# A change to a kernel

A Trainium2 kernel in raw Bass. Each change is traced through the code before it is run; then its result is given, and at the end why.

## The inputs

From the reference program:

~~~python
kernel_name = 'mk_gnn_resnorm_d4_gnn_r16_7f1e6d'
~~~

The reference program's inputs, by name, type and shape:

~~~text
x: float32 [3125, 256]
src: int32 [103125]
dst: int32 [103125]
edge_type_32: int32 [103125]
edge_weight: float32 [103125]
edge_weight1: float32 [103125, 1]
node_vec: float32 [3125]
L0_gnn_Wq: float32 [256, 256]
L0_gnn_bq: float32 [256]
L0_gnn_Wk: float32 [256, 256]
L0_gnn_bk: float32 [256]
L0_gnn_Wv: float32 [256, 256]
L0_gnn_bv: float32 [256]
L0_gnn_Wskip: float32 [256, 256]
L0_gnn_bskip: float32 [256]
L0_gnn_gamma: float32 [256]
L0_gnn_beta: float32 [256]
L1_gnn_bases: float32 [8, 256, 256]
L1_gnn_w_comp: float32 [32, 8]
L2_gnn_fc1_w: float32 [256, 256]
L2_gnn_attn_l1: float32 [8, 32]
L2_gnn_attn_r1: float32 [8, 32]
L2_gnn_bias1: float32 [256]
L2_gnn_fc2_w: float32 [256, 256]
L2_gnn_attn_l2: float32 [1, 256]
L2_gnn_attn_r2: float32 [1, 256]
L2_gnn_bias2: float32 [256]
L2_gnn_wb0: float32 [256, 256]
L2_gnn_bb0: float32 [256]
L2_gnn_wb1: float32 [256, 512]
L2_gnn_bb1: float32 [256]
L3_gnn_gat_w: float32 [256, 256]
L3_gnn_gat_a_src: float32 [4, 64]
L3_gnn_gat_a_tgt: float32 [4, 64]
L3_gnn_gat_b: float32 [256]
L3_gnn_ln_local_g: float32 [256]
L3_gnn_ln_local_b: float32 [256]
L3_gnn_ln_global_g: float32 [256]
L3_gnn_ln_global_b: float32 [256]
L3_gnn_ln2_g: float32 [256]
L3_gnn_ln2_b: float32 [256]
L3_gnn_in_proj_w: float32 [512, 256]
L3_gnn_conv_w: float32 [256, 4]
L3_gnn_conv_b: float32 [256]
L3_gnn_x_proj_w: float32 [48, 256]
L3_gnn_dt_proj_w: float32 [256, 16]
L3_gnn_dt_proj_b: float32 [256]
L3_gnn_A_log: float32 [256, 16]
L3_gnn_D_param: float32 [256]
L3_gnn_out_proj_w: float32 [256, 256]
L3_gnn_wl: float32 [256, 256]
L3_gnn_wg: float32 [256, 256]
L3_gnn_ff1_w: float32 [512, 256]
L3_gnn_ff1_b: float32 [512]
L3_gnn_ff2_w: float32 [256, 512]
L3_gnn_ff2_b: float32 [256]
~~~

## The kernel

This version passes the check below. Parts that the changes do not touch are left out, as marked.

~~~python
from contextlib import ExitStack
import concourse.bass as bass
from concourse import mybir
F32 = mybir.dt.float32
I32 = mybir.dt.int32
BF16 = mybir.dt.bfloat16
ALU = mybir.AluOpType
ACT = mybir.ActivationFunctionType
X = mybir.AxisListType.X
P = 128
N = 3125
E = 103125
F = 256
T = (N + P - 1) // P
NP = T * P
RELS = 32
BASES = 8
EP = 125
EC = E // EP
HIST_HI, HIST_LO = 50, 64
HB = 32
# ... lines 22 to 27 stand in the diff
META = WORDS * S
CHUNKS_MAX = 2 * ((E + E // P + (RUN - 1) * T) // RUN + T + 1)
FAR = 1.0e6
LOW = -1.0e30
EPS = 1e-5
assert E == EP * EC and HIST_HI * HIST_LO == NP and EC_PAD % (2 * HB) == 0
class Steps:
    def __init__(self, eng, sem, base=0):
        self.eng, self.sem, self.base, self.n = eng, sem, base, 0
    def add(self, ins):
        ins.then_inc(self.sem, 1)
        self.n += 1
    def wait(self):
        self.eng.wait_ge(self.sem, self.base + self.n)
    def do(self, ins):
        self.add(ins)
        self.wait()
# ... lines 45 to 48 left out
def rows_of(vec):
    return vec.rearrange("(a f) -> a f", a=1)
def on_all(vec, n=P):
    return rows_of(vec).to_broadcast([n, vec.shape[0]])
def prime(pool, dr, spare, sem):
    pool.dma_start(spare[:], dr["info"][0:1, :]).then_inc(sem, 16)
def tile_loop(nc, eng, first, end):
    return nc.Fori(first, end, engines=(eng.engine,), head_slot={eng.engine: 0})
def finish(nc, sems):
    nc.clear_and_free_semaphores(sems)
    nc.all_engine_barrier()
def count_edges(nc, io, dr, runs, runs_stored):
    with ExitStack() as ctx:
        def sb(name, shape, dt=F32):
            return ctx.enter_context(nc.sbuf_tensor(name, shape, dt))
        names = ["e_pads", "e_loaded", "e_iota", "e_steps", "e_casts", "e_hot0", "e_hot1", "e_summed0", "e_summed1",
                 "e_zeroed", "e_hist", "e_counts", "e_packed", "e_runs", "e_stored"]
        sems = {n[2:]: nc.alloc_semaphore(n) for n in names}
        hot, summed = [sems["hot0"], sems["hot1"]], [sems["summed0"], sems["summed1"]]
        W = EC + RUN
        HALF = EC // 2
        dst = sb("e_dst", [EP, EC_PAD], I32)
        src = sb("e_src", [EP, W], I32)
# ... lines 72 to 77 left out
        iota = sb("e_io", [EP, HIST_LO], BF16)
        ones_at = {k: [sb(f"e_hot{k}{b}", [EP, HB, HIST_HI if k[1] == "h" else HIST_LO], BF16) for b in range(2)]
                   for k in parts}
        zero = sb("e_zero", [EP, HIST_LO], BF16)
        counts = sb("e_counts_sb", [HIST_HI, 2, HIST_LO])
        ps = ctx.enter_context(nc.psum_tensor("e_ps", [HIST_HI, 2, 512], F32))
        block = ctx.enter_context(nc.Block())
        @block.sync
        def _(sp):
            sp.wait_ge(sems["pads"], 3)
            sp.dma_start(dst[:, 0:EC], io["dst"].rearrange("(p c) -> p c", p=EP)).then_inc(sems["loaded"], 16)
            for tile, name in ((src, "src"), (rel, "edge_type_32"), (nrm, "edge_weight1")):
                flat = io[name] if name != "edge_weight1" else io[name].rearrange("e a -> (e a)")
                rows = flat.rearrange("(p c) -> p c", p=EP)
                sp.dma_start(tile[:, 0:EC], rows).then_inc(sems["loaded"], 16)
                sp.dma_start(tile[0:EP - 1, EC:W], rows[1:EP, 0:RUN]).then_inc(sems["loaded"], 16)
            sp.wait_ge(sems["runs"], 2 * RUN)
# ... lines 95 to 98 left out
                sp.dma_start(dr[name].rearrange("(h l) -> h l", h=HIST_HI), counts[:, k, :]).then_inc(sems["stored"], 16)
            sp.wait_ge(sems["stored"], 16 * 2)
        @block.gpsimd
        def _(pool):
            nc.gpsimd.memset(src[:, EC:W], 0).then_inc(sems["pads"], 1)
            nc.gpsimd.memset(rel[:, EC:W], 0).then_inc(sems["pads"], 1)
            nc.gpsimd.memset(nrm[:, EC:W], 0.0).then_inc(sems["pads"], 1)
            nc.gpsimd.iota(iota_i[:], [[1, HIST_LO]], base=0, channel_multiplier=0).then_inc(sems["iota"], 1)
        @block.vector
        def _(v):
            st = Steps(v, sems["steps"])
# ... lines 110 to 112 left out
            v.wait_ge(sems["iota"], 1)
            st.do(nc.vector.tensor_copy(iota[:], iota_i[:]))
            v.wait_ge(sems["loaded"], 16 * 7)
# ... lines 116 to 138 left out
            act.wait_ge(sems["loaded"], 16 * 7)
# ... lines 140 to 142 left out
                nc.scalar.activation(runs[:, 0:HALF, s], packed[:, s:s + HALF], ACT.Copy).then_inc(sems["runs"], 1)
                nc.scalar.activation(runs[:, 0:HALF, RUN + s].bitcast(F32), nrm[:, s:s + HALF],
                                     ACT.Copy).then_inc(sems["runs"], 1)
            for s in range(RUN):
                nc.scalar.activation(runs[:, HALF:EC, s], packed[:, HALF + s:EC + s], ACT.Copy).then_inc(sems["runs"], 1)
                nc.scalar.activation(runs[:, HALF:EC, RUN + s].bitcast(F32), nrm[:, HALF + s:EC + s],
                                     ACT.Copy).then_inc(sems["runs"], 1)
            act.wait_ge(sems["runs"], 4 * RUN)
# ... lines 151 to 156 left out
            pe.wait_ge(sems["steps"], 1)
# ... lines 158 to 171 left out
def order_nodes(nc, io, dr, runs_stored):
    with ExitStack() as ctx:
        def sb(name, shape, dt=F32):
            return ctx.enter_context(nc.sbuf_tensor(name, shape, dt))
        names = ["n_pad", "n_degrees", "n_loaded", "n_iota", "n_steps", "n_starts", "n_stored", "n_reloaded", "n_keys",
                 "n_keys_stored", "n_info", "n_scattered", "n_limits", "n_signs", "n_placed"]
        sems = {n[2:]: nc.alloc_semaphore(n) for n in names}
        deg_all = sb("n_degall", [P, NP])
        junk = sb("n_junk", [P, NP], BF16)
        row = sb("n_row", [1, NP])
        cum = sb("n_cum", [1, NP])
        zero = sb("n_zero", [1, NP])
        deg, start, key, nv = (sb("n_" + k, [P, T]) for k in ("deg", "start", "key", "nv"))
        node_i = sb("n_nodei", [P, T], I32)
        sign, signs = [sb(f"n_sign{k}", [P, NP], BF16) for k in range(2)], sb("n_signs", [P, T, 2])
        at_least, above, total = sb("n_atleast", [P, T]), sb("n_above", [P, T]), sb("n_total", [P, 1])
        place = sb("n_place", [P, T], I32)
        info = sb("n_infosb", [P, T, 4], I32)
# ... lines 190 to 192 left out
        block = ctx.enter_context(nc.Block())
        by_col = "(t p) -> p t"
        whole = (T - 1) * P
# ... lines 196 to 206 left out
                sp.wait_ge(sems["pad"], 1)
# ... lines 208 to 214 left out
                sp.wait_ge(sems["stored"], 16)
# ... lines 216 to 219 left out
        def _(pool):
            nc.gpsimd.memset(nv[:], 1.0e30).then_inc(sems["pad"], 1)
            nc.gpsimd.iota(lane_i[:], [[0, 1]], base=0, channel_multiplier=1).then_inc(sems["iota"], 1)
            nc.gpsimd.iota(col_i[:], [[1, P]], base=0, channel_multiplier=0).then_inc(sems["iota"], 1)
            nc.gpsimd.iota(node_i[:], [[P, T]], base=0, channel_multiplier=1).then_inc(sems["iota"], 1)
            pool.wait_ge(sems["info"], 4)
            for t in range(T):
                pool.wait_ge(sems["placed"], t + 1)
                pool.indirect_dma_start(out=dr["info"], in_=info[:, t, :], in_offset=None,
                                        out_offset=bass.IndirectOffsetOnAxis(ap=place[:, t:t + 1], axis=0)
                                        ).then_inc(sems["scattered"], 16)
            pool.wait_ge(sems["scattered"], 16 * T)
        @block.vector
        def _(v):
            st = Steps(v, sems["steps"])
            v.wait_ge(sems["iota"], 3)
# ... lines 236 to 243 left out
            v.wait_ge(sems["loaded"], 16 * 4)
# ... lines 245 to 247 left out
            def others(t):
                own = deg[:, t:t + 1]
                lo, hi = t * P, (t + 1) * P
# ... lines 251 to 266 left out
            def rank(t):
# ... lines 268 to 274 left out
                else:
                    others(t)
                    st.wait()
                    st.do(v.tensor_reduce(total[:], cnt[:, 0:4], X, ALU.add))
                    v.tensor_copy(place[:, t:t + 1], total[:]).then_inc(sems["placed"], 1)
# ... lines 280 to 282 left out
            v.tensor_copy(info[:, :, 0], node_i[:]).then_inc(sems["info"], 1)
            v.wait_ge(sems["reloaded"], 16)
            v.tensor_copy(info[:, :, 1], start[:]).then_inc(sems["info"], 1)
            v.tensor_copy(info[:, :, 2], deg[:]).then_inc(sems["info"], 1)
            v.wait_ge(sems["keys"], 1)
            v.tensor_copy(info[:, :, 3].bitcast(F32), key[:]).then_inc(sems["info"], 1)
# ... lines 289 to 291 left out
        def _(act):
            act.wait_ge(sems["degrees"], 32)
            act.wait_ge(sems["limits"], 2)
            for t in range(T):
                if by_act(t):
                    turn = acts(t) // 2
                    if turn > 1:
                        act.wait_ge(sems["signs"], 2 * turn - 2)
                    for k, (lo, hi, limit) in enumerate(((0, t * P, at_least), ((t + 1) * P, NP, above))):
                        if lo < hi:
# ... lines 302 to 312 stand in the diff
        per_i = sb("f_per", [1, 3, T], I32)
# ... lines 314 to 319 stand in the diff
        block = ctx.enter_context(nc.Block())
        @block.sync
        def _(sp):
            with nc.allow_non_contiguous_dma(reason="records of four words"):
                sp.dma_start(kp["info"][:], dr["info"].rearrange("(t p) w -> p t w", p=P)).then_inc(sems["loaded"], 16)
                sp.dma_start(first[:], dr["info"].rearrange("(t p) w -> p w t", p=P)[0:1, 2, :]
                             ).then_inc(sems["loaded"], 16)
            sp.wait_ge(sems["loaded"], 32)
        @block.gpsimd
        def _(pool):
            nc.gpsimd.iota(i1[:], [[1, P]], base=0, channel_multiplier=0).then_inc(sems["iota"], 1)
            nc.gpsimd.iota(i2[:], [[0, 1]], base=0, channel_multiplier=1).then_inc(sems["iota"], 1)
            nc.gpsimd.iota(i3[:], [[1, S]], base=0, channel_multiplier=0).then_inc(sems["iota"], 1)
# ... lines 333 to 348 stand in the diff
            st.add(v.tensor_copy(tile_no[:], tile_i[:]))
            st.add(v.tensor_copy(f1[:], i1[:]))
            st.add(v.tensor_copy(f2[:], i2[:]))
            st.add(v.tensor_copy(kp["slot_no"][:], i3[:]))
            st.wait()
            st.add(v.tensor_scalar(kp["ident"][:], f1[:], f2[:], None, ALU.is_equal))
            v.wait_ge(sems["loaded"], 32)
            st.do(v.tensor_copy(kp["deg"][:], kp["info"][:, :, 2]))
            st.add(v.tensor_scalar(kp["has_edges"][:], kp["deg"][:], 1.0, None, ALU.min))
            st.do(v.tensor_scalar(kp["inv_deg"][:], kp["deg"][:], 1.0, None, ALU.max))
# ... lines 359 to 362 left out
            st.do(v.tensor_scalar(per[:, 0, :], per_i[:, 0, :], 2.0, None, ALU.max))
            st.do(v.tensor_scalar(per[:, 1, :], per[:, 0, :], 1.0, None, ALU.add))
            st.do(v.tensor_copy(per_i[:, 1, :], per[:, 1, :]))
            st.do(v.tensor_scalar(per_i[:, 1, :], per_i[:, 1, :], 1, None, ALU.logical_shift_right))
            st.do(v.tensor_copy(per[:, 1, :], per_i[:, 1, :]))
            st.do(v.tensor_tensor(per[:, 2, :], per[:, 0, :], per[:, 1, :], ALU.subtract))
# ... lines 369 to 519 stand in the diff
    return ins
def product(pe, out, lhs_t, weight, bias=None, ones=None, start=True, stop=True):
    parts = lhs_t.shape[1]
    for k in range(parts):
        ins = pe.matmul(out, lhs_t[:, k, :], weight[:, k, :], start=start and k == 0,
                        stop=stop and bias is None and k == parts - 1)
    if bias is not None:
        ins = pe.matmul(out, ones, bias, start=False, stop=stop)
    return ins
def halves(w):
    return w.rearrange("(k p) o -> p k o", p=P)
def normal_stats(v, st, sems, small, src):
# ... lines 532 to 535 left out
def normal_apply(v, st, sems, small, out, src, n, gain=None, offset=None):
# ... lines 537 to 547 left out
def tile_of(buf, t):
    if isinstance(t, int):
        return buf[:, t, :]
    return buf[:, bass.ds(t, 1), :].rearrange("p a f -> p (a f)")
# ... lines 552 to 556 left out
PRODUCTS = {
# ... lines 558 to 560 left out
}
VECTORS = {
    "conv": ["L0_gnn_gamma", "L0_gnn_beta"],
    "gat1": ["L2_gnn_bias1", "L2_gnn_attn_l2", "L2_gnn_attn_r2"],
    "gat2": ["L2_gnn_bias2", "L3_gnn_gat_a_src", "L3_gnn_gat_a_tgt"],
# ... lines 566 to 572 stand in the diff
    def __init__(self, eng, kp, t):
        def read(row, at, least, most):
            return eng.value_load(kp["sched"][0:1, row, bass.ds(at, 1)], min_val=least, max_val=most)
        code = read(CODE, t, 0, (CHUNKS_MAX // 2 << TAIL_BITS) + T)
        count = read(COUNT, t, 2, E // S + 2)
        self.before, self.pairs = code >> TAIL_BITS, count >> 1
# ... lines 579 to 586 left out
FIRST_BUF, SECOND = 3, 4
# ... lines 588 to 619 left out
def visit(eng, kp, t, chunk, in_first=None):
# ... lines 621 to 634 left out
def edge_layer(nc, io, dr, kp, layer):
    cfg = LAYERS[layer]
    H, width, values, table = cfg["heads"], cfg["width"], cfg["values"], dr[cfg["table"]]
    D = F // H
    nxt, handed = NEXT.get(layer), HANDED.get(layer)
    weights, biases = PRODUCTS[layer]
    scans = layer == "gat2"
    with ExitStack() as ctx:
        def sb(name, shape, dt=F32):
            return ctx.enter_context(nc.sbuf_tensor(f"{layer}_{name}", shape, dt))
# ... lines 645 to 651 left out
        begun, zeroed, folded = sem("begun"), sem("zeroed"), sem("folded")
        pace, steps, logits_ready, probs_ready = sem("pace"), sem("steps"), sem("logits_ready"), sem("probs_ready")
        loaded, rows_ready, written, xt_ready = sem("loaded"), sem("rows_ready"), sem("written"), sem("xt_ready")
        turned, made, pre_gelu, gelu_done = sem("turned"), sem("made"), sem("pre_gelu"), sem("gelu_done")
        new_x, ended, summed, added = sem("new_x"), sem("ended"), sem("summed"), sem("added")
        sems = {"stats": sem("stats"), "variance": sem("variance"), "root": sem("root")}
        index = [sb(f"index{b}", [P, S], I32) for b in range(3)]
# ... lines 659 to 679 left out
        HN = nxt[1] if nxt else 0
        wide = F + 2 * HN
        wt = {n: sb("w_" + n, [P, 2, wide if nxt and n == nxt[2] else F]) for n in weights}
        bias = {n: sb("b_" + n, [1, F]) for n in biases}
        xt, ht = sb("xt", [P, 2, P]), sb("ht", [P, 2, P])
        stage = sb("stage", [P, F + HN])
        node = sb("node", [P, 2], I32)
        banks = [ctx.enter_context(nc.psum_tensor(f"{layer}_ps{k}", [P, 512], F32)) for k in range(5 if nxt else 2)]
# ... lines 688 to 693 left out
        block = ctx.enter_context(nc.Block())
# ... lines 695 to 753 left out
        def _(v):
            PER, PRO, END, TILE, START = kp["counts"][layer]
# ... lines 756 to 848 left out
                st.add(v.tensor_copy(node[:, 0:1], kp["info"][:, bass.ds(t, 1), 0]))
                st.add(v.tensor_copy(node[:, 1:2], kp["info"][:, bass.ds(t, 1), 3]))
# ... lines 851 to 872 left out
                    st.do(v.scalar_tensor_tensor(out[:], ps[0][:, 0:F], kp["inv_deg"][:, bass.ds(t, 1)], out[:],
                                                 ALU.mult, ALU.add))
# ... lines 875 to 1025 left out
def layer_norm(v, st, sems, small, out, src, gain=None, offset=None):
# ... lines 1027 to 1029 left out
def relation_layer(nc, io, dr, kp):
    J, C = P // S, 2 * S
    HN, wide = 8, F + 16
    with ExitStack() as ctx:
        def sb(name, shape, dt=F32):
            return ctx.enter_context(nc.sbuf_tensor("rel_" + name, shape, dt))
# ... lines 1036 to 1042 left out
        loaded, iota_made, zeroed, cleared = sem("loaded"), sem("iota"), sem("zeroed"), sem("cleared")
# ... lines 1044 to 1046 left out
        taken, summed, steps, folded = sem("taken"), sem("summed"), sem("steps"), sem("folded")
        new_x, turned, xt_ready, made = sem("new_x"), sem("turned"), sem("xt_ready"), sem("made")
        rows_ready, written, pace, pace_pe = sem("rows_ready"), sem("written"), sem("pace"), sem("pace_pe")
        sems = {"stats": sem("stats"), "variance": sem("variance"), "root": sem("root")}
        bases = sb("bases", [P, BASES, 2, F])
        comp = sb("comp", [P, 4 * BASES])
        record, words = sb("record", [C, J, 3 * S]), sb("words", [C, 3, P])
        coming, norm = sb("coming", [P, C], I32), sb("norm", [P, C])
        hot, hot_t = sb("hot", [P, C, RELS]), sb("hott", [P, 4, P])
        index = [sb(f"index{b}", [P, S], I32) for b in range(3)]
# ... lines 1057 to 1063 left out
        left, right = sb("left", [P, F]), sb("right", [P, F])
        fc1 = sb("fc1", [P, 2, wide])
        xt, stage, node = sb("xt", [P, 2, P]), sb("stage", [P, F + HN]), sb("node", [P, 2], I32)
# ... lines 1067 to 1069 left out
        bank = [ctx.enter_context(nc.psum_tensor(f"rel_ps{k}", [P, 512], F32)) for k in range(8)]
# ... lines 1071 to 1075 left out
        ps_t = ps_end[:, 0:F].rearrange("p (k c) -> p k c", k=2)
        as_heads = "p (h d) -> p h d"
        LOADS = 4 + BASES + 4
        START, END = 13, 12
        block = ctx.enter_context(nc.Block())
# ... lines 1081 to 1178 left out
                    st.add(v.tensor_copy(mine[:, 0:1], kp["info"][:, bass.ds(t, 1), 3].bitcast(F32)))
                    st.do(v.tensor_copy(mine[:, 1:2], kp["info"][:, bass.ds(t, 1), 0]))
# ... lines 1181 to 1187 left out
                    st.do(v.tensor_tensor(kp["info"][:, bass.ds(t, 1), 3], tally[:, 0:1], tally[:, 1:2], ALU.subtract))
# ... lines 1189 to 1400 left out
def attend_and_scan(nc, io, dr, kp):
    H, D, NS, R = 4, F // 4, 16, 16
    width = F + H
    with ExitStack() as ctx:
        def sb(name, shape, dt=F32):
            return ctx.enter_context(nc.sbuf_tensor("m_" + name, shape, dt))
# ... lines 1407 to 1524 left out
            def project(t):
                pe.wait_ge(sems["rows"], t * 16 + 16)
                transposed(pe, ps_t, xs, kp["ident"][:]).then_inc(sems["turned"], 1)
                pe.wait_ge(sems["xt"], t + 1)
                for m in range(4):
                    for k in range(2):
                        ins = pe.matmul(ps_xz[:, m, :], w_in[:, k, m * P:(m + 1) * P], xst[:, k, :], start=k == 0,
                                        stop=k == 1)
                ins.then_inc(sems["xz"], 1)
# ... lines 1534 to 1594 left out
            def turn(t):
                act.wait_ge(sems["turned"], t + 1)
                act.activation(xst[:], ps_t, ACT.Copy).then_inc(sems["xt"], 1)
# ... lines 1598 to 1649 left out
        def _(v):
            START, PER, CONV = 38, 40, 11
            G_PER, G_PRO, G_END = 11, 3, 2
# ... lines 1653 to 1843 left out
def join(nc, io, dr, kp, result):
    B = 5
    assert T % B == 0 and (B * P) % 2 == 0
    W = B * P // 2
    with ExitStack() as ctx:
        def sb(name, shape, dt=F32):
            return ctx.enter_context(nc.sbuf_tensor("j_" + name, shape, dt))
# ... lines 1851 to 1867 left out
        region = [ctx.enter_context(nc.psum_tensor(f"j_ps{k}", [P, 6, F], F32)) for k in range(2)]
# ... lines 1869 to 1872 left out
        def _(sp):
            for n in vectors:
                sp.dma_start(vec[n][:], on_all(io["L3_gnn_" + n])).then_inc(sems["loaded"], 16)
            with nc.allow_non_contiguous_dma(reason="one word per hidden unit"):
                sp.dma_start(b1[:], io["L3_gnn_ff1_b"].rearrange("(m p) -> p m", p=P)).then_inc(sems["loaded"], 16)
            for dst, src in ((wl, halves(io["wl"])), (wg, halves(io["wg"])), (w1, halves(io["ff1"])),
                             (w2, halves(io["ff2"])), (b2, rows_of(io["L3_gnn_ff2_b"]))):
                sp.dma_start(dst[:], src).then_inc(sems["loaded"], 16)
# ... lines 1881 to 1903 left out
            def turn(dst, src):
                for j in range(B):
                    for k in range(2):
                        ins = pe.transpose(dst[:, j, k * P:(k + 1) * P], src[:, j, k * P:(k + 1) * P], ident)
                ins.then_inc(sems["turned"], 1)
# ... lines 1909 to 1966 left out
        def _(v):
            BEFORE, PER = 4, 81
# ... lines 1969 to 2003 left out
            with tile_loop(nc, v, 0, T // B) as i:
# ... lines 2005 to 2022 left out
                v.tensor_tensor(h[:], u[:], ha[:], ALU.add).then_inc(sems["turn"], 1)
# ... lines 2024 to 2027 left out
                v.wait_ge(sems["written"], i * (16 * B) + 16)
                st.add(v.tensor_copy(node[:], kp["info"][:, tiles, 0]))
                normalise(st, i, 4, o, h, done="out_ready")
                assert st.n == PER, st.n
    finish(nc, [sems[n] for n in names])
def network(nc, io, result):
    def scratch(name, shape, dt=F32):
        return nc.dram_tensor("scratch_" + name, shape, dt).ap()
# ... lines 2036 to 2042 stand in the diff
        "scan_y": scratch("scan_y", (NP, F)), "bc": scratch("bc", (32, P)),
    }
    with ExitStack() as ctx:
        runs = ctx.enter_context(nc.sbuf_tensor("e_runs_sb", [EP, EC, 2 * RUN], I32))
        runs_stored = nc.alloc_semaphore("runs_stored")
        count_edges(nc, io, dr, runs, runs_stored)
        order_nodes(nc, io, dr, runs_stored)
        finish(nc, [runs_stored])
    with ExitStack() as ctx:
        def sb(name, shape, dt=F32):
            return ctx.enter_context(nc.sbuf_tensor("k_" + name, shape, dt))
        kp = {
# ... lines 2055 to 2066 stand in the diff
            elif name == "last":
                attend_and_scan(nc, io, dr, kp)
            elif name == "join":
                join(nc, io, dr, kp, result)
            else:
                edge_layer(nc, io, dr, kp, name)
# ... lines 2073 to 2100 left out
~~~

## The check

Each version is built for the chip and then run in the instruction-level simulator with its race detector on. The run must end, and the outputs must be finite and agree with the reference within bounds. A version can fail by a data race, a semaphore race, a deadlock, NaN or inf, wrong values, a read of memory that it has not written, or a refusal by the build. The simulator fills memory that was never written with NaN and refuses most reads of bytes that still belong to an earlier tile.

## Change 1, to the kernel above

~~~diff
--- before.py
+++ after.py
@@ -22,6 +22,7 @@
 EC_PAD = 832
 S = 8
 RUN = 16
+AT_ONCE = 3
 MB = 4
 NB = S // MB
 WORDS = 5
@@ -302,11 +303,11 @@
                             act.activation(sign[turn % 2][:, lo:hi], deg_all[:, lo:hi], ACT.Sign, bias=limit[:, t:t + 1],
                                            accum_out=signs[:, t, k:k + 1]).then_inc(sems["signs"], 1)
     finish(nc, list(sems.values()))
-def fetch_nodes(nc, io, dr, kp):
+def fetch_nodes(nc, io, dr, kp, pr):
     with ExitStack() as ctx:
         def sb(name, shape, dt=F32):
             return ctx.enter_context(nc.sbuf_tensor(name, shape, dt))
-        names = ["f_loaded", "f_steps", "f_zero", "f_nodes", "f_iota"]
+        names = ["f_loaded", "f_steps", "f_zero", "f_pad", "f_iota"]
         sems = {n[2:]: nc.alloc_semaphore(n) for n in names}
         first = sb("f_first", [1, T], I32)
         tile_i, tile_no = sb("f_tilei", [1, T], I32), sb("f_tileno", [1, T])
@@ -314,6 +315,7 @@
         per = sb("f_perf", [1, 3, T])
         cum = sb("f_cum", [1, 3, T])
         zero = sb("f_zero_sb", [1, T])
+        more, cum_more, all_records = sb("f_more", [1, T]), sb("f_cummore", [1, T]), sb("f_allrecords", [1, T])
         deg_i = sb("f_degi", [P, T], I32)
         i1, i2, i3 = sb("f_i1", [P, P], I32), sb("f_i2", [P, 1], I32), sb("f_i3", [P, S], I32)
         f1, f2 = sb("f_f1", [P, P]), sb("f_f2", [P, 1])
@@ -333,16 +335,21 @@
             nc.gpsimd.iota(tile_i[:], [[1, T]], base=1, channel_multiplier=0).then_inc(sems["iota"], 1)
             nc.gpsimd.memset(kp["x"][:], 0.0).then_inc(sems["zero"], 1)
             pool.wait_ge(sems["zero"], 1)
-            pool.wait_ge(sems["loaded"], 32)
-            for t in range(T):
-                pool.indirect_dma_start(out=kp["x"][:, t, :], out_offset=None, in_=io["x"],
-                                        in_offset=bass.IndirectOffsetOnAxis(ap=kp["info"][:, t, 0:1], axis=0),
-                                        bounds_check=N - 1, oob_is_err=False).then_inc(sems["nodes"], 16)
-            pool.wait_ge(sems["nodes"], 16 * T)
+        @block.scalar
+        def _(act):
+            full = N // P
+            for i, k in enumerate(("k", "v", "q", "skip")):
+                act.dma_start(pr["w"][:, :, i * F:(i + 1) * F], halves(io["L0_gnn_W" + k])).then_inc(pr["loaded"], 16)
+                act.dma_start(pr["bias"][:, i * F:(i + 1) * F], on_all(io["L0_gnn_b" + k])).then_inc(pr["loaded"], 16)
+            act.dma_start(pr["x"][:, 0:full, :], io["x"][0:full * P, :].rearrange("(t p) f -> p t f", p=P)
+                          ).then_inc(pr["loaded"], 16)
+            act.wait_ge(sems["pad"], 1)
+            act.dma_start(pr["x"][0:N - full * P, full, :], io["x"][full * P:N, :]).then_inc(pr["loaded"], 16)
         @block.vector
         def _(v):
             st = Steps(v, sems["steps"])
             st.add(v.memset(zero[:], 0.0))
+            v.memset(pr["x"][:, T - 1, :], 0.0).then_inc(sems["pad"], 1)
             st.add(v.memset(kp["sched"][:], 0))
             st.add(v.memset(kp["ones"][:], 1.0))
             v.wait_ge(sems["iota"], 4)
@@ -369,151 +376,234 @@
             st.do(v.tensor_copy(kp["sched"][:, COUNT, 0:T], per[:, 0, :]))
             for k in (CHUNKS, RECORDS, USES):
                 st.do(v.tensor_tensor_scan(cum[:, k, :], per[:, k, :], zero[:], 0.0, ALU.add, ALU.add))
+                if k == RECORDS:
+                    st.add(v.tensor_copy(all_records[:], cum[:, k, :]))
                 st.do(v.tensor_copy(kp["sched"][:, k, 1:T + 1], cum[:, k, :]))
             st.do(v.tensor_tensor(cum[:, RECORDS, :], cum[:, RECORDS, :], cum[:, USES, :], ALU.subtract))
             st.do(v.tensor_copy(kp["sched"][:, TAILS, 1:T + 1], cum[:, RECORDS, :]))
             st.do(v.scalar_tensor_tensor(kp["sched"][:, CODE, 1:T + 1], cum[:, USES, :], float(1 << TAIL_BITS),
                                          cum[:, RECORDS, :], ALU.mult, ALU.add))
+            st.do(v.tensor_scalar(more[:], per[:, 1, :], float(-AT_ONCE), 0.0, ALU.add, ALU.max))
+            st.do(v.tensor_tensor_scan(cum_more[:], more[:], zero[:], 0.0, ALU.add, ALU.add))
+            st.add(v.tensor_copy(kp["sched"][:, MORE, 1:T + 1], cum_more[:]))
+            st.do(v.tensor_tensor(more[:], more[:], cum_more[:], ALU.subtract))
+            st.do(v.scalar_tensor_tensor(more[:], more[:], float(AT_ONCE), per[:, 1, :], ALU.add, ALU.subtract))
+            st.do(v.tensor_tensor(kp["sched"][:, MORE_AT, 0:T], more[:], all_records[:], ALU.add))
             st.do(v.tensor_scalar(kp["sched"][:, LATER, 0:T], per[:, 0, :], -2.0, None, ALU.add))
             st.do(v.tensor_tensor(cum[:, USES, :], cum[:, USES, :], tile_no[:], ALU.subtract))
             st.do(v.scalar_tensor_tensor(kp["sched"][:, LATER_CODE, 1:T + 1], cum[:, USES, :], float(1 << TAIL_BITS),
                                          cum[:, RECORDS, :], ALU.mult, ALU.add))
     finish(nc, list(sems.values()))
-def bounds(eng, kp, t):
-    lo = eng.value_load(kp["sched"][0:1, 1, bass.ds(t, 1)], min_val=0, max_val=CHUNKS_MAX // 2)
-    hi = eng.value_load(kp["sched"][0:1, 1, bass.ds(t + 1, 1)], min_val=1, max_val=CHUNKS_MAX // 2)
-    return lo, hi
-def build_slots(nc, io, dr, kp):
+def build_slots(nc, io, dr, kp, pr):
     with ExitStack() as ctx:
         def sb(name, shape, dt=F32):
             return ctx.enter_context(nc.sbuf_tensor(name, shape, dt))
-        names = ["b_zero", "b_steps", "b_index", "b_runs", "b_slots", "b_stored", "b_pace", "b_begun", "b_ended",
-                 "b_loaded", "b_tile", "b_turned", "b_xt", "b_made", "b_row", "b_written", "b_kept"]
+        names = ["b_numbers", "b_tables", "b_steps", "b_runs0", "b_runs1", "b_free", "b_slots", "b_stored",
+                 "b_turned", "b_xt", "b_made", "b_row", "b_kept", "b_written0", "b_written1", "b_pace",
+                 "b_moreindex", "b_moreruns", "b_moreslots", "b_morestored", "b_moresteps"]
         sems = {n[2:]: nc.alloc_semaphore(n) for n in names}
-        edge = sb("b_edge", [P, 1])
-        edge_i = sb("b_edgei", [P, 1], I32)
-        left = sb("b_left", [P, 1])
-        run = sb("b_run", [P, 2, RUN], I32)
-        src, kind = sb("b_src", [P, RUN], I32), sb("b_kind", [P, RUN], I32)
-        number = sb("b_number", [P, RUN])
-        off, on = sb("b_off", [P, RUN]), sb("b_on", [P, RUN])
-        slot_i = sb("b_sloti", [P, RUN], I32)
-        slots = sb("b_slots_sb", [P, RUN // S, WORDS, S])
-        slots_i = slots[:].bitcast(I32)
-        w, bias = sb("p_w", [P, 2, 4 * F]), sb("p_b", [1, 4 * F])
-        x_all = sb("p_xall", [P, T, F])
-        tile = [sb(f"p_tile{k}", [P, F]) for k in range(2)]
-        xt = [sb(f"p_xt{k}", [P, 2, P]) for k in range(2)]
-        row = sb("p_row", [P, 2 * F])
-        ps_t = [ctx.enter_context(nc.psum_tensor(f"p_pst{k}", [P, 4, P], F32))[:, 0:2, :] for k in range(2)]
-        ps = [ctx.enter_context(nc.psum_tensor(f"p_ps{k}", [P, 512], F32)) for k in range(2)]
-        full = N // P
-        LOADS = 2 + 8
+        x_in = [nc.alloc_semaphore(f"b_x{t}") for t in range(T)]
+        W = AT_ONCE * RUN
+        run = [sb(f"b_run{k}", [P, AT_ONCE, 2, RUN], I32) for k in range(2)]
+        slots = [sb(f"b_slots_sb{k}", [P, AT_ONCE * RUN // S, WORDS, S]) for k in range(2)]
+        runs_in, written = ([sems[f"{n}{k}"] for k in range(2)] for n in ("runs", "written"))
+        starts = [None] + [sb(f"b_start{k}", [P, T], I32) for k in range(1, AT_ONCE)]
+        slot_i, number = sb("b_sloti", [P, W], I32), sb("b_number", [P, W])
+        src, kind = sb("b_src", [P, W], I32), sb("b_kind", [P, W], I32)
+        off, on = sb("b_off", [P, W]), sb("b_on", [P, W])
+        edge, left = sb("b_edge", [P, T]), sb("b_left", [P, T])
+        edge_i, more_run = sb("b_edgei", [P, 1], I32), sb("b_morerun", [P, 2, RUN], I32)
+        more_slots = sb("b_moreslots_sb", [P, RUN // S, WORDS, S])
+        xt = [[sb(f"p_xt{k}{j}", [P, 2, P]) for j in range(2)] for k in range(2)]
+        row = [sb(f"p_row{j}", [P, 2 * F]) for j in range(2)]
+        ps_t = [[ctx.enter_context(nc.psum_tensor(f"p_pst{k}{j}", [P, 4, P], F32))[:, 0:2, :] for j in range(2)]
+                for k in range(2)]
+        ps = [[ctx.enter_context(nc.psum_tensor(f"p_ps{k}{j}", [P, 512], F32)) for j in range(2)] for k in range(2)]
+        LOADS = 8 + 2
         PER = 11
         block = ctx.enter_context(nc.Block())
         two = "p (k s) -> p k s"
+        def more_of(eng, t):
+            lo = eng.value_load(kp["sched"][0:1, MORE, bass.ds(t, 1)], min_val=0, max_val=CHUNKS_MAX // 2)
+            hi = eng.value_load(kp["sched"][0:1, MORE, bass.ds(t + 1, 1)], min_val=0, max_val=CHUNKS_MAX // 2)
+            return lo, hi
         @block.vector
         def _(v):
-            v.memset(run[:], 0).then_inc(sems["zero"], 1)
-            v.wait_ge(sems["zero"], 2)
-            v.tensor_copy(number[:], slot_i[:]).then_inc(sems["zero"], 1)
-            v.wait_ge(sems["zero"], 3)
+            st = Steps(v, sems["steps"])
+            for k in range(2):
+                v.memset(run[k][:], 0).then_inc(sems["tables"], 1)
+            v.memset(more_run[:], 0).then_inc(sems["tables"], 1)
+            for k in range(1, AT_ONCE):
+                v.tensor_scalar(starts[k][:], kp["info"][:, :, 1], float(k * RUN), None, ALU.add
+                                ).then_inc(sems["tables"], 1)
+            st.add(v.tensor_scalar(edge[:], kp["info"][:, :, 1], float(W), None, ALU.add))
+            st.add(v.tensor_scalar(left[:], kp["deg"][:], float(-W), None, ALU.add))
+            v.wait_ge(sems["numbers"], 1)
+            st.do(v.tensor_copy(number[:], slot_i[:]))
+            def unpack(t):
+                j = t % 2
+                st.do(v.tensor_scalar(on[:], number[:], kp["deg"][:, t:t + 1], None, ALU.is_lt))
+                st.do(v.tensor_scalar(off[:], on[:], -FAR, FAR, ALU.mult, ALU.add))
+                if t > 1:
+                    v.wait_ge(sems["stored"], 16 * (t - 1))
+                v.wait_ge(runs_in[j], 16 * AT_ONCE * (t // 2 + 1))
+                words, weights = run[j][:, :, 0, :], run[j][:, :, 1, :].bitcast(F32)
+                out = slots[j]
+                st.add(v.tensor_scalar(src[:].rearrange("p (r s) -> p r s", s=RUN), words, 5, None,
+                                       ALU.logical_shift_right))
+                st.add(v.tensor_scalar(kind[:].rearrange("p (r s) -> p r s", s=RUN), words, RELS - 1, None,
+                                       ALU.bitwise_and))
+                st.add(v.tensor_tensor(out[:, :, 3, :].rearrange("p (r h) s -> p r h s", r=AT_ONCE),
+                                       weights.rearrange("p r (h s) -> p r h s", s=S),
+                                       on[:].rearrange("p (r h s) -> p r h s", s=S, r=AT_ONCE), ALU.mult))
+                st.wait()
+                v.sem_inc(sems["free"], 1)
+                st.add(v.tensor_scalar(out[:, :, 1, :], off[:].rearrange(two, s=S), LOW / FAR, None, ALU.mult))
+                st.add(v.tensor_tensor(out[:, :, 0, :].bitcast(I32), src[:].rearrange(two, s=S),
+                                       off[:].rearrange(two, s=S), ALU.add))
+                st.add(v.tensor_tensor(out[:, :, 2, :], src[:].rearrange(two, s=S), off[:].rearrange(two, s=S), ALU.add))
+                st.add(v.tensor_copy(out[:, :, 4, :], kind[:].rearrange(two, s=S)))
+                st.wait()
+                v.sem_inc(sems["slots"], 1)
+            def keep(t):
+                j = t % 2
+                v.wait_ge(sems["made"], 2 * t + 1)
+                if t > 1:
+                    v.wait_ge(written[j], 16 * (t // 2))
+                v.tensor_tensor(row[j][:], ps[0][j][:], pr["bias"][:, 0:2 * F], ALU.add).then_inc(sems["row"], 1)
+                v.wait_ge(sems["made"], 2 * t + 2)
+                for i, k in enumerate(("a", "b")):
+                    v.tensor_tensor(kp[k][:, t, :], ps[1][j][:, i * F:(i + 1) * F],
+                                    pr["bias"][:, (2 + i) * F:(3 + i) * F], ALU.add).then_inc(sems["kept"], 1)
+            for t in range(T):
+                unpack(t)
+                if t:
+                    keep(t - 1)
+            keep(T - 1)
             with tile_loop(nc, v, 0, T) as t:
-                lo, hi = bounds(v, kp, t)
-                st = Steps(v, sems["steps"], t * 2 + lo * PER)
-                st.add(v.tensor_copy(edge[:], kp["info"][:, bass.ds(t, 1), 1]))
-                st.add(v.tensor_copy(left[:], kp["deg"][:, bass.ds(t, 1)]))
-                st.wait()
-                v.sem_inc(sems["begun"], 1)
-                with v.Fori(lo, hi) as c:
-                    st = Steps(v, sems["steps"], t * 2 + 2 + c * PER)
-                    v.tensor_copy(edge_i[:], edge[:]).then_inc(sems["index"], 1)
-                    st.do(v.tensor_scalar(on[:], number[:], left[:], None, ALU.is_lt))
-                    st.do(v.tensor_scalar(off[:], on[:], -FAR, FAR, ALU.mult, ALU.add))
-                    st.add(v.tensor_scalar(edge[:], edge[:], float(RUN), None, ALU.add))
-                    st.add(v.tensor_scalar(left[:], left[:], float(-RUN), None, ALU.add))
-                    v.wait_ge(sems["runs"], (c + 1) * 16)
-                    v.wait_ge(sems["stored"], c * 16 + 16)
-                    st.add(v.tensor_scalar(src[:], run[:, 0, :], 5, None, ALU.logical_shift_right))
-                    st.do(v.tensor_scalar(kind[:], run[:, 0, :], RELS - 1, None, ALU.bitwise_and))
-                    st.add(v.tensor_tensor(slots_i[:, :, 0, :], src[:].rearrange(two, s=S),
-                                           off[:].rearrange(two, s=S), ALU.add))
-                    st.add(v.tensor_scalar(slots[:, :, 1, :], off[:].rearrange(two, s=S), LOW / FAR, None, ALU.mult))
-                    st.add(v.tensor_tensor(slots[:, :, 2, :], src[:].rearrange(two, s=S),
-                                           off[:].rearrange(two, s=S), ALU.add))
-                    st.add(v.tensor_tensor(slots[:, :, 3, :], run[:, 1, :].bitcast(F32).rearrange(two, s=S),
-                                           on[:].rearrange(two, s=S), ALU.mult))
-                    st.add(v.tensor_copy(slots[:, :, 4, :], kind[:].rearrange(two, s=S)))
-                    st.wait()
-                    v.sem_inc(sems["slots"], 1)
-                    assert st.n == PER
+                lo, hi = more_of(v, t)
+                with v.If(hi > lo):
+                    with v.Fori(lo, hi) as c:
+                        st = Steps(v, sems["moresteps"], c * PER)
+                        st.do(v.tensor_scalar(on[:, 0:RUN], number[:, 0:RUN], left[:, bass.ds(t, 1)], None, ALU.is_lt))
+                        v.tensor_copy(edge_i[:], edge[:, bass.ds(t, 1)]).then_inc(sems["moreindex"], 1)
+                        st.do(v.tensor_scalar(off[:, 0:RUN], on[:, 0:RUN], -FAR, FAR, ALU.mult, ALU.add))
+                        st.add(v.tensor_scalar(left[:, bass.ds(t, 1)], left[:, bass.ds(t, 1)], float(-RUN), None, ALU.add))
+                        v.wait_ge(sems["moreruns"], (c + 1) * 16)
+                        v.wait_ge(sems["morestored"], c * 16 + 16)
+                        st.add(v.tensor_scalar(edge[:, bass.ds(t, 1)], edge[:, bass.ds(t, 1)], float(RUN), None, ALU.add))
+                        st.add(v.tensor_scalar(src[:, 0:RUN], more_run[:, 0, :], 5, None, ALU.logical_shift_right))
+                        st.do(v.tensor_scalar(kind[:, 0:RUN], more_run[:, 0, :], RELS - 1, None, ALU.bitwise_and))
+                        src_c, off_c, on_c, kind_c = (x[:, 0:RUN].rearrange(two, s=S) for x in (src, off, on, kind))
+                        st.add(v.tensor_tensor(more_slots[:, :, 0, :].bitcast(I32), src_c, off_c, ALU.add))
+                        st.add(v.tensor_scalar(more_slots[:, :, 1, :], off_c, LOW / FAR, None, ALU.mult))
+                        st.add(v.tensor_tensor(more_slots[:, :, 2, :], src_c, off_c, ALU.add))
+                        st.add(v.tensor_tensor(more_slots[:, :, 3, :],
+                                               more_run[:, 1, :].bitcast(F32).rearrange(two, s=S), on_c, ALU.mult))
+                        st.add(v.tensor_copy(more_slots[:, :, 4, :], kind_c))
+                        st.wait()
+                        v.sem_inc(sems["moreslots"], 1)
+                        assert st.n == PER, st.n
         @block.gpsimd
         def _(pool):
-            nc.gpsimd.iota(slot_i[:], [[1, RUN]], base=0, channel_multiplier=0).then_inc(sems["zero"], 1)
+            nc.gpsimd.iota(slot_i[:], [[1, W]], base=0, channel_multiplier=0).then_inc(sems["numbers"], 1)
+            pool.wait_ge(sems["tables"], 2 + AT_ONCE)
+            for t in range(T):
+                pool.indirect_dma_start(out=kp["x"][:, t, :], out_offset=None, in_=io["x"],
+                                        in_offset=bass.IndirectOffsetOnAxis(ap=kp["info"][:, t, 0:1], axis=0),
+                                        bounds_check=N - 1, oob_is_err=False).then_inc(x_in[t], 16)
+                if t > 1:
+                    pool.wait_ge(sems["free"], t - 1)
+                for k in range(AT_ONCE):
+                    first = kp["info"][:, t, 1:2] if k == 0 else starts[k][:, t:t + 1]
+                    pool.indirect_dma_start(out=run[t % 2][:, k, :, :].rearrange("p a s -> p (a s)"), out_offset=None,
+                                            in_=dr["runs"], in_offset=bass.IndirectOffsetOnAxis(ap=first, axis=0),
+                                            bounds_check=E - 1, oob_is_err=False).then_inc(runs_in[t % 2], 16)
             with tile_loop(nc, pool, 0, T) as t:
-                lo, hi = bounds(pool, kp, t)
-                with pool.Fori(lo, hi) as c:
-                    pool.wait_ge(sems["slots"], c + 1)
-                    pool.sem_inc(sems["pace"], 1)
-                    pool.wait_ge(sems["index"], c + 1)
-                    pool.sem_inc(sems["pace"], 1)
-                    pool.indirect_dma_start(out=run[:].rearrange("p k s -> p (k s)"), out_offset=None, in_=dr["runs"],
-                                            in_offset=bass.IndirectOffsetOnAxis(ap=edge_i[:, 0:1], axis=0),
-                                            bounds_check=E - 1, oob_is_err=False).then_inc(sems["runs"], 16)
+                lo, hi = more_of(pool, t)
+                with pool.If(hi > lo):
+                    with pool.Fori(lo, hi) as c:
+                        pool.wait_ge(sems["moreslots"], c + 1)
+                        pool.sem_inc(sems["pace"], 1)
+                        pool.wait_ge(sems["moreindex"], c + 1)
+                        pool.sem_inc(sems["pace"], 1)
+                        pool.indirect_dma_start(out=more_run[:].rearrange("p k s -> p (k s)"), out_offset=None,
+                                                in_=dr["runs"],
+                                                in_offset=bass.IndirectOffsetOnAxis(ap=edge_i[:, 0:1], axis=0),
+                                                bounds_check=E - 1, oob_is_err=False).then_inc(sems["moreruns"], 16)
         @block.sync
         def _(sp):
-            sp.sem_inc(sems["stored"], 16)
-            sp.sem_inc(sems["slots"], 1)
+            sp.sem_inc(sems["morestored"], 16)
+            sp.sem_inc(sems["moreslots"], 1)
+            whole, one = "p k w s -> p k (w s)", "k p w -> p k w"
+            for t in range(T):
+                at = sp.value_load(kp["sched"][0:1, RECORDS, t:t + 1], min_val=0, max_val=CHUNKS_MAX // 2)
+                if t:
+                    sp.wait_ge(sems["stored"], 16 * t)
+                sp.wait_ge(sems["slots"], t + 1)
+                sp.dma_start(dr["slots"][bass.ds(at * 2, AT_ONCE * 2)].rearrange(one, p=P),
+                             slots[t % 2][:].rearrange(whole, s=S)).then_inc(sems["stored"], 16)
+            last = sp.value_load(kp["sched"][0:1, RECORDS, T:T + 1], min_val=1, max_val=CHUNKS_MAX // 2)
+            sp.wait_ge(sems["stored"], 16 * T)
+            sp.dma_start(dr["slots"][bass.ds(last * 2, 2)].rearrange(one, p=P),
+                         slots[(T - 1) % 2][:, 0:2].rearrange(whole, s=S)).then_inc(sems["stored"], 16)
+            sp.wait_ge(sems["stored"], 16 * (T + 1))
             with tile_loop(nc, sp, 0, T) as t:
-                lo, hi = bounds(sp, kp, t)
-                with sp.Fori(lo, hi) as c:
-                    sp.wait_ge(sems["slots"], c + 2)
-                    sp.dma_start(dr["slots"][bass.ds(c * 2, 2)].rearrange("k p w -> p k w"),
-                                 slots[:].rearrange("p k w s -> p k (w s)")).then_inc(sems["stored"], 16)
-            last = sp.value_load(kp["sched"][0:1, 1, T:T + 1], min_val=1, max_val=CHUNKS_MAX // 2)
-            sp.dma_start(dr["slots"][bass.ds(last * 2, 2)].rearrange("k p w -> p k w"),
-                         slots[:].rearrange("p k w s -> p k (w s)")).then_inc(sems["stored"], 16)
-            sp.wait_ge(sems["stored"], last * 16 + 32)
-            sp.sem_inc(sems["ended"], 1)
+                lo, hi = more_of(sp, t)
+                base = sp.value_load(kp["sched"][0:1, MORE_AT, bass.ds(t, 1)], min_val=0, max_val=CHUNKS_MAX // 2)
+                with sp.If(hi > lo):
+                    with sp.Fori(lo, hi) as c:
+                        at = (base + c).with_bounds(min_val=0, max_val=CHUNKS_MAX // 2)
+                        sp.wait_ge(sems["moreslots"], c + 2)
+                        sp.dma_start(dr["slots"][bass.ds(at * 2, 2)].rearrange(one, p=P),
+                                     more_slots[:].rearrange(whole, s=S)).then_inc(sems["morestored"], 16)
+            total = sp.value_load(kp["sched"][0:1, MORE, T:T + 1], min_val=0, max_val=CHUNKS_MAX // 2)
+            sp.wait_ge(sems["morestored"], total * 16 + 16)
+            sp.sem_inc(sems["pace"], 1)
         @block.tensor
         def _(pe):
-            pe.wait_ge(sems["loaded"], 16 * LOADS)
-            with tile_loop(nc, pe, 0, T) as t:
+            pe.wait_ge(pr["loaded"], 16 * LOADS)
+            def turn(t):
+                j = t % 2
+                for k, tile in enumerate((pr["x"][:, t, :], kp["x"][:, t, :])):
+                    if t > 1:
+                        pe.wait_ge(sems["xt"], 2 * (t - 2) + k + 1)
+                    if k:
+                        pe.wait_ge(x_in[t], 16)
+                    transposed(pe, ps_t[k][j], tile, kp["ident"][:]).then_inc(sems["turned"], 1)
+            def project(t):
+                j = t % 2
                 for k in range(2):
-                    pe.wait_ge(sems["tile"], t * 2 + k + 1)
-                    transposed(pe, ps_t[k], tile[k], kp["ident"][:]).then_inc(sems["turned"], 1)
-                for k in range(2):
-                    pe.wait_ge(sems["xt"], t * 2 + k + 1)
-                    product(pe, ps[k][:], xt[k], w[:, :, k * 512:(k + 1) * 512], bias[:, k * 512:(k + 1) * 512],
-                            kp["ones"][:, :]).then_inc(sems["made"], 1)
+                    pe.wait_ge(sems["xt"], 2 * t + k + 1)
+                    if t > 1:
+                        if k == 0:
+                            pe.wait_ge(sems["row"], t - 1)
+                        else:
+                            pe.wait_ge(sems["kept"], 2 * (t - 1))
+                    product(pe, ps[k][j][:], xt[k][j], pr["w"][:, :, k * 512:(k + 1) * 512]).then_inc(sems["made"], 1)
+            turn(0)
+            for t in range(T):
+                if t < T - 1:
+                    turn(t + 1)
+                project(t)
         @block.scalar
         def _(act):
-            act.sem_inc(sems["written"], 16)
-            for i, k in enumerate(("k", "v", "q", "skip")):
-                act.dma_start(w[:, :, i * F:(i + 1) * F], halves(io["L0_gnn_W" + k])).then_inc(sems["loaded"], 16)
-                act.dma_start(bias[:, i * F:(i + 1) * F], rows_of(io["L0_gnn_b" + k])).then_inc(sems["loaded"], 16)
-            act.activation(x_all[:, full, :], kp["x"][:, 0, :], ACT.Copy).then_inc(sems["row"], 1)
-            act.wait_ge(sems["row"], 1)
-            act.dma_start(x_all[:, 0:full, :], io["x"][0:full * P, :].rearrange("(t p) f -> p t f", p=P)
-                          ).then_inc(sems["loaded"], 16)
-            act.dma_start(x_all[0:N - full * P, full, :], io["x"][full * P:N, :]).then_inc(sems["loaded"], 16)
-            act.wait_ge(sems["loaded"], 16 * LOADS)
-            with tile_loop(nc, act, 0, T) as t:
+            def turned(t):
+                j = t % 2
                 for k in range(2):
-                    act.activation(tile[k][:], tile_of((x_all, kp["x"])[k], t), ACT.Copy).then_inc(sems["tile"], 1)
-                for k in range(2):
-                    act.wait_ge(sems["turned"], t * 2 + k + 1)
-                    act.activation(xt[k][:], ps_t[k], ACT.Copy).then_inc(sems["xt"], 1)
-                act.wait_ge(sems["made"], t * 2 + 1)
-                act.wait_ge(sems["written"], t * 16 + 16)
-                act.activation(row[:], ps[0][:], ACT.Copy).then_inc(sems["row"], 1)
-                act.wait_ge(sems["row"], t + 2)
-                act.dma_start(dr["kv"][bass.ds(t * P, P), :], row[:]).then_inc(sems["written"], 16)
-                act.wait_ge(sems["made"], t * 2 + 2)
-                act.activation(tile_of(kp["a"], t), ps[1][:, 0:F], ACT.Copy).then_inc(sems["kept"], 1)
-                act.activation(tile_of(kp["b"], t), ps[1][:, F:2 * F], ACT.Copy).then_inc(sems["kept"], 1)
-            act.wait_ge(sems["written"], T * 16 + 16)
-    finish(nc, list(sems.values()))
+                    if t > 1:
+                        act.wait_ge(sems["made"], 2 * (t - 2) + k + 1)
+                    act.wait_ge(sems["turned"], 2 * t + k + 1)
+                    act.activation(xt[k][j][:], ps_t[k][j], ACT.Copy).then_inc(sems["xt"], 1)
+            turned(0)
+            for t in range(T):
+                if t < T - 1:
+                    turned(t + 1)
+                act.wait_ge(sems["row"], t + 1)
+                act.dma_start(dr["kv"][t * P:(t + 1) * P, :], row[t % 2][:]).then_inc(written[t % 2], 16)
+            for j in range(2):
+                act.wait_ge(written[j], 16 * ((T + 1 - j) // 2))
+    finish(nc, [*sems.values(), *x_in, pr["loaded"]])
 def transposed(pe, ps, tile, ident, parts=2):
     for k in range(parts):
         ins = pe.transpose(ps[:, k, :], tile[:, k * P:(k + 1) * P], ident)
@@ -566,7 +656,7 @@
 }
 NEXT = {"gat1": ("gat2", 1, "fc2"), "gat2": ("gat3", 4, "gat")}
 HANDED = {"conv": "x1", "gat1": "gat2", "gat2": "gat3"}
-CHUNKS, RECORDS, USES, COUNT, CODE, TAILS, LATER, LATER_CODE = range(8)
+CHUNKS, RECORDS, USES, COUNT, CODE, TAILS, LATER, LATER_CODE, MORE, MORE_AT = range(10)
 TAIL_BITS = 5
 TAIL_BUF = 2
 class Visit:
@@ -2036,7 +2126,7 @@
     dr = {
         "indeg": scratch("indeg", (NP,)), "outdeg": scratch("outdeg", (NP,)), "starts": scratch("starts", (NP,)),
         "keys": scratch("keys", (NP,)), "info": scratch("info", (NP, 4), I32),
-        "runs": scratch("runs", (E, 2 * RUN), I32), "slots": scratch("slots", (CHUNKS_MAX + 2, P, META)),
+        "runs": scratch("runs", (E, 2 * RUN), I32), "slots": scratch("slots", (CHUNKS_MAX + 6, P, META)),
         "kv": scratch("kv", (NP, 2 * F)), "x1": scratch("x1", (NP, F)),
         "gat1": scratch("gat1", (NP, F + 8)), "gat2": scratch("gat2", (NP, F + 1)),
         "gat3": scratch("gat3", (NP, F + 4)), "scan_x": scratch("scan_x", (NP, F)),
@@ -2055,12 +2145,17 @@
             "info": sb("info", [P, T, 4], I32), "x": sb("x", [P, T, F]), "a": sb("a", [P, T, F]),
             "b": sb("b", [P, T, F]), "er": sb("er", [P, T, 8]), "den": sb("den", [P, T, 4]),
             "top": sb("top", [P, T, 4]), "deg": sb("deg", [P, T]), "has_edges": sb("has", [P, T]),
-            "inv_deg": sb("inv", [P, T]), "sched": sb("sched", [1, 8, 32], I32), "ident": sb("ident", [P, P]),
+            "inv_deg": sb("inv", [P, T]), "sched": sb("sched", [1, 10, 32], I32), "ident": sb("ident", [P, P]),
             "ones": sb("ones", [1, P]), "slot_no": sb("slotno", [P, S]),
             "counts": COUNTS,
         }
-        fetch_nodes(nc, io, dr, kp)
-        build_slots(nc, io, dr, kp)
+        with ExitStack() as projections:
+            def held(name, shape):
+                return projections.enter_context(nc.sbuf_tensor("p_" + name, shape, F32))
+            pr = {"x": held("xall", [P, T, F]), "w": held("w", [P, 2, 4 * F]), "bias": held("bias", [P, 4 * F]),
+                  "loaded": nc.alloc_semaphore("p_loaded")}
+            fetch_nodes(nc, io, dr, kp, pr)
+            build_slots(nc, io, dr, kp, pr)
         for name in ("conv", "rel", "gat1", "gat2", "last", "join"):
             if name == "rel":
                 relation_layer(nc, io, dr, kp)
~~~

### Trace

1. The diff, in order.
- Constant `AT_ONCE = 3`. `fetch_nodes` takes `pr`; semaphore `f_nodes` becomes `f_pad`; three [1, T] tiles `more`, `cum_more`, `all_records`.
- Pool loses the `loaded` wait and the x gathers. A scalar block issues ten loads on `pr["loaded"]`. Vector zeroes `pr["x"][:, T-1, :]`.
- New sched rows MORE (8) and MORE_AT (9).
- `bounds` goes. `build_slots` becomes an unrolled pass of 3 runs per tile with double `run`, `slots`, `xt`, `row`, `ps_t`, `ps`, followed by a dynamic loop for the runs beyond three.
- Bias moves from a matmul to a Vector add.
- `slots` in DRAM has CHUNKS_MAX + 6 rows; sched has 10 rows; `pr` is allocated around both phases.

2. Space. `kp` is about 81 KB per partition, `pr` 25600 + 8192 + 4096 = 37888 bytes, and the `b_`/`p_` tiles about 13 KB. This is far under 208 KiB. PSUM: four `p_pst` and four `p_ps` of 2 KiB each give exactly 8 banks. Each matmul output is 512 fp32, one bank. Semaphores: 21 + 25 + 1, small against the 256 on the core, of which some are reserved.

3. Loads that stay in flight across the barrier. Four weights, four biases, the block of 24 tiles and the last 53 rows make 10; PE waits `16 * LOADS` = 160. Can the memset of tile 24 land over the 53 rows? `act.wait_ge(sems["pad"], 1)` precedes that DMA; the other load covers tiles 0..23. Vector reads `pr["bias"]` without its own wait, but only after `made`, which follows PE's wait of the full 160. `p_loaded` is not in the first `finish`, so nothing clears it early.

4. Waits that went with the removed gathers. Pool's `loaded` 32 is gone; `sp.wait_ge(sems["loaded"], 32)` remains before the barrier, so `kp["info"]` is present in `build_slots`. The zero of `kp["x"]` is awaited by Pool before the barrier, so the new gathers land after it. Padding nodes are out of bounds and keep zero.

5. Schedule arithmetic. `per[:, 1]` is r, runs per tile, at least 1. `more` = max(r−3, 0); M is its inclusive sum, stored at 1..T; column 0 is zero from the memset. `more - cum_more` = −Mexc; adding 3 and subtracting r gives 3−r−Mexc; adding the inclusive `all_records` gives Rexc+3−Mexc. For r = 1, 5, 4: M = 0, 2, 3; MORE_AT = 3, 4, 7; tile 1 has c = 0, 1 and writes 4, 5; its records are 1..5, the first three from the fast pass. Tile 2 has c = 2 and writes 9, its records being 6..9. Exact. Is `all_records` copied before `cum[RECORDS]` is changed? The following `st.do` waits for it. Each later step that depends on another has an intervening `do`.

6. DRAM overlap. A tile with r = 1 writes three records, two of them spilling into the next tile's area. Does a spill survive? `sp.wait_ge(sems["stored"], 16 * t)` lets the earlier store land before the next one is issued, which rewrites them if they belong to it, and so on down. The last tile's spill at R_T is rewritten after a wait of 400, and the extra loop starts only after 416. The extra records lie strictly inside tiles with r > 3, so no spill hits them later. Upper bound: at*2+6 ≤ CHUNKS_MAX+6, the new size.

7. Run buffers. Vector's setup increments `tables` 2+1+2 = 5, and Pool waits `2 + AT_ONCE` = 5. Tile 0 waits `runs0` ≥ 48, tile 1 `runs1` ≥ 48, tile 2 `runs0` ≥ 96, tile 24 `runs0` ≥ 624 = 13·48. Could a later gather fill the count? Gathers for tile 2 need `free` ≥ 1, incremented after unpack 0 passed its wait and finished all three readers of `run`. A wait is always for everything issued on that semaphore. Out-of-range rows keep zero or finite old words, and `on` = 0 masks them.

8. Slot buffers. Unpack t waits `stored` ≥ 16(t−1): at t = 2, 16, so store 0 has landed; at t = 24, 368, stores 0..22. Only one store is in flight, so completions of different stores cannot mix. Vector's `src`, `kind`, `on`, `off` are reused after `st.wait()` each time. The views are [P,3,16] against `src` as (r s), and [P,6,8] split into r=3, h=2: shapes agree.

9. Projection. PE runs turn0, turn1, project0, turn2, project1. turn2 waits `xt` ≥ 1 and 2, both copies of tile 0. Activation's turned(2) waits `made` ≥ 1, 2 before overwriting `xt[k][0]`. project(2) waits `row` ≥ 1 and `kept` ≥ 2, so keep(0) has left both banks. keep(2) waits `written0` ≥ 16, the store of tile 0. PE and the readers thus never share a bank at once. Last: `written0` waits 16·13, `written1` 16·12, matching 13 even and 12 odd tiles. `row` = one PSUM input plus one SBUF input over 512 elements, a legal pair for Vector.

10. Can this close a cycle? keep(t−1) needs project(t−1), which follows turn(t) in PE, needing `x_in[t]`. Pool issues that gather before waiting `free` ≥ t−1, which unpack(t−2) supplied earlier. turned(t) precedes Activation's wait for `row` ≥ t and needs only project(t−2). Unpack(t) needs store t−2, which needs only `slots` ≥ t−1. No engine needs something from behind itself.

11. Extra loop. PER: on, off, left, edge, src, kind and five outputs = 11. `edge_i` is read from `edge` without a step count; is the later add to `edge` a write after an unfinished read? `v.wait_ge(sems["moreruns"], (c + 1) * 16)` implies Pool saw `moreindex` ≥ c+1, the copy's own increment. `more_slots` at c = 0 uses SP's seed 16, at c = 1 it needs 32, the first store. `more_run` is refilled only at `moreslots` ≥ c+1. Vector cannot increment `moreslots` before SP's seed, since it needs `moreruns`, and Pool waits for that seed. With no extras, all engines skip and SP's final wait is 16, met.

12. Names and builder. `bounds` may have callers in parts left out. `v.If` and `with_bounds` have no printed use in the passing version, and SP now loads 26 values unrolled; the Trainium skill does not say how these are handled. `pace` gets increments from Pool and SP, but no printed line waits on it.

13. Weighing. No printed line shows a fault. The riskiest new access is the overlapping three-record store, closed by `sp.wait_ge(sems["stored"], 16 * t)`; next is the reuse of `run[t % 2]`, closed by the `free` wait. The remaining risk is builder handling of the new forms. The forecast is that the version passes.

Verdict before the run: it passes the check (chance of passing: 80 in 100).

### Result

The version passed the check. It also gave the right result on a Trainium2 chip.

## Why change 1 passed

A near version failed with a semaphore race:

~~~text
SemaphoreRace: DVE (I-1142) waits for semaphore $114 b_written >= 16, which can be met by Activation (I-3055) (incremented it to 16) and also by Activation (I-3063) (incremented it to 32): on hardware the wait may pass after either.
~~~

From that version to this one:

~~~diff
--- before.py
+++ after.py
@@ -400,5 +400,5 @@
             return ctx.enter_context(nc.sbuf_tensor(name, shape, dt))
         names = ["b_numbers", "b_tables", "b_steps", "b_runs0", "b_runs1", "b_free", "b_slots", "b_stored",
-                 "b_turned", "b_xt", "b_made", "b_row", "b_kept", "b_written", "b_pace",
+                 "b_turned", "b_xt", "b_made", "b_row", "b_kept", "b_written0", "b_written1", "b_pace",
                  "b_moreindex", "b_moreruns", "b_moreslots", "b_morestored", "b_moresteps"]
         sems = {n[2:]: nc.alloc_semaphore(n) for n in names}
@@ -407,5 +407,5 @@
         run = [sb(f"b_run{k}", [P, AT_ONCE, 2, RUN], I32) for k in range(2)]
         slots = [sb(f"b_slots_sb{k}", [P, AT_ONCE * RUN // S, WORDS, S]) for k in range(2)]
-        runs_in = [sems["runs0"], sems["runs1"]]
+        runs_in, written = ([sems[f"{n}{k}"] for k in range(2)] for n in ("runs", "written"))
         starts = [None] + [sb(f"b_start{k}", [P, T], I32) for k in range(1, AT_ONCE)]
         slot_i, number = sb("b_sloti", [P, W], I32), sb("b_number", [P, W])
@@ -470,5 +470,5 @@
                 v.wait_ge(sems["made"], 2 * t + 1)
                 if t > 1:
-                    v.wait_ge(sems["written"], 16 * (t - 1))
+                    v.wait_ge(written[j], 16 * (t // 2))
                 v.tensor_tensor(row[j][:], ps[0][j][:], pr["bias"][:, 0:2 * F], ALU.add).then_inc(sems["row"], 1)
                 v.wait_ge(sems["made"], 2 * t + 2)
@@ -601,6 +601,7 @@
                     turned(t + 1)
                 act.wait_ge(sems["row"], t + 1)
-                act.dma_start(dr["kv"][t * P:(t + 1) * P, :], row[t % 2][:]).then_inc(sems["written"], 16)
-            act.wait_ge(sems["written"], T * 16)
+                act.dma_start(dr["kv"][t * P:(t + 1) * P, :], row[t % 2][:]).then_inc(written[t % 2], 16)
+            for j in range(2):
+                act.wait_ge(written[j], 16 * ((T + 1 - j) // 2))
     finish(nc, [*sems.values(), *x_in, pr["loaded"]])
 def transposed(pe, ps, tile, ident, parts=2):
~~~

The easiest place to break is the reuse of `row[j]`. Activation issues the store of tile 0 after `row` ≥ 1 and the store of tile 1 after `row` ≥ 2, without waiting for the first, so both can be in flight. Tile 2 then overwrites `row[0]` and needs the store of tile 0 alone.

The near version counted both stores on one semaphore. The message shows that its DVE wait `b_written >= 16` could be met by I-3055 (to 16) or I-3063 (to 32), likely the stores of tiles 0 and 1. The Trainium skill's page on DMA gives the deciding rule: engines finish independently, so two DMAs in flight on one semaphore can fill a count before the earlier has landed.

Here `v.wait_ge(written[j], 16 * (t // 2))` stands before the write of `row[j]`. Store t is issued after keep(t) raised `row`, and keep(t) had waited for all earlier stores of its parity: 16 at t = 2, 192 at t = 24 (the 12 stores of tiles 0 to 22). Each semaphore thus has one store in flight. The final waits are 208 and 192, for 13 even and 12 odd tiles.

The near version was not run on a chip.

The trace in hindsight. The forecast was right. Step 9 came nearest: its `written0` ≥ 16 and 13 and 12 stores recount correctly, but it never asks whether two stores share a semaphore in flight, as steps 7 and 8 do for the gathers and slot stores.

Step 10 has two false words. "needs only project(t−2)": turned(t) also waits `turned` ≥ 2t+k+1, from PE's turn(t). "needs only `slots` ≥ t−1": store t−2 also waits `stored` ≥ 16(t−2) when t > 2. Both are met by earlier work, so no cycle follows.

Step 12 rested on left-out lines and unseen builder behaviour; the pass settles that `If`, `with_bounds`, the 26 loads and the removal of `bounds` build.

To carry over. When a change double-buffers a tile that DMAs store from, check whether a reuse wait can come while a store from the other buffer, which it does not count, is in flight on the same semaphore with a store that it counts. If so, give each buffer its own, and confirm that each store on it that a reuse wait does not count is ordered after that wait or after the stores that it counts.
